# A change to a kernel

A Trainium2 kernel in raw Bass. Each change is traced through the code before it is run; then its result is given, and at the end why.

## The kernel

This version passes the check below. Parts that the changes do not touch are left out, as marked.

~~~python
from contextlib import ExitStack
import concourse.bass as bass
from concourse import mybir
F32 = mybir.dt.float32
F32R = mybir.dt.float32r
ALU = mybir.AluOpType
ACT = mybir.ActivationFunctionType
AX_X = mybir.AxisListType.X
P = 128
def gated_xattn_moe(nc, x, ctx, g_xattn, g_ffn, Wq, bq, Wk, bk, Wv, bv, Wo, bo,
                    Wg, bg, W1, b1, W2, b2, out):
    B, NQ, D = x.shape
    _, NK, KD = ctx.shape
    HEADS = 16
    HD = D // HEADS
    SCALE = float(HD) ** -0.5
    LN_EPS, GATE_EPS = 1e-5, 1e-12
    KT = 12
    KP = NK // KT
    HQ = HEADS * NQ
    HALF = HQ // 2
    SIDE = P // 2
    CR = KD + 1
    GT = 4
    NG = KT // GT
    CK = GT * KP
    MT = HQ // P
    MN = MT * NG
    PAIRS = HEADS // 2
    PQ = 2 * NQ
    VW = 32
    J, R = 4, 2
    TOK = B * NQ
    TT = TOK // P
    NE, HID = W1.shape[0], W1.shape[2]
    SL = HID // P
    NU = NE * SL
    CH = TOK // HALF
# ... lines 39 to 45 stand in the diff
            return stack.enter_context(nc.sbuf_tensor(name, shape, dt))
        def psum(name, shape):
            return stack.enter_context(nc.psum_tensor(name, shape, F32))
        def sem(name):
            return stack.enter_context(nc.semaphore(name))
        x1_dram = nc.dram_tensor("x1_scratch", [TOK, D], F32, kind="Internal").ap()
        scores_ps = psum("scores_ps", [P, 2, 2, 512])
        prep_ps = psum("prep_ps", [P, 2, 512])
        pv_ps = psum("pv_ps", [P, 512])
        misc_ps = psum("misc_ps", [P, 512])
        ident = sb("ident", [P, P])
# ... lines 57 to 64 left out
        wo = sb("wo", [P, D])
        gate_in = sb("gate_in", [P, 2])
        gate_tanh = sb("gate_tanh", [P, 2])
        bo_b = sb("bo_b", [NQ, D])
        bo_gated = sb("bo_gated", [NQ, D])
        wg = sb("wg", [P, NE])
# ... lines 71 to 83 stand in the diff
        ctxT = sb("ctxT", [CR, KT, KP])
        key_h = sb("key_h", [P, KT, KP], F32R)
        key_l = sb("key_l", [P, KT, KP], F32R)
        maxT = sb("maxT", [MT, P], F32R)
        keys = sb("keys", [P, 2, 2, 2, KT, KP], F32R)
# ... lines 89 to 95 left out
        val_all = sb("val_all", [P, 2, KT, PAIRS, VW])
# ... lines 97 to 100 left out
        x1 = [sb(f"x1_{k}", [NQ, D]) for k in range(2)]
# ... lines 102 to 107 left out
        xn2 = sb("xn2", [NQ, D])
# ... lines 109 to 112 left out
        heads = sb("heads", [NQ, D])
        headsT = sb("headsT", [P, NQ])
# ... lines 115 to 123 stand in the diff
        lmax = sb("lmax", [P, TT])
        lexp = sb("lexp", [P, TT, NE])
# ... lines 126 to 139 stand in the diff
        x1_loaded = sem("x1_loaded")
# ... lines 141 to 144 left out
        tanh_ready = sem("tanh_ready")
# ... lines 146 to 152 stand in the diff
        ln_rstd = [sem(f"ln{n}_rstd") for n in (1, 2)]
        ln_done = [sem(f"ln{n}_done") for n in (1, 2)]
        xn_transposed = sem("xn_transposed")
        xnT_copied = sem("xnT_copied")
# ... lines 157 to 172 left out
        maxT_ready = sem("maxT_ready")
# ... lines 174 to 176 left out
        scored = sem("scored")
        exp_done = sem("exp_done")
        pv_done = sem("pv_done")
        acc_copied = sem("acc_copied")
        acc_transposed = sem("acc_transposed")
        den_ready = sem("den_ready")
        heads_ready = sem("heads_ready")
# ... lines 184 to 187 left out
        x1_ready = sem("x1_ready")
# ... lines 189 to 196 stand in the diff
        gates_transposed = sem("gates_transposed")
# ... lines 198 to 207 stand in the diff
        x1_b = x1_dram.rearrange("(b q) d -> b q d", q=NQ)
# ... lines 209 to 227 left out
        def _(sp):
            sp.dma_start(x_res[0][:], x[0]).then_inc(x_res_loaded[0], 16)
            sp.dma_start(nat[0][:, :, 0:KD], ctx_v[0]).then_inc(nat_loaded[0], 16)
            sp.wait_ge(early_loaded, EARLY_LOADS * 16)
            sp.wait_ge(nat_loaded[0], 16)
            sp.dma_start(x_res[1][:], x[1]).then_inc(x_res_loaded[1], 16)
            sp.dma_start(nat[1][:, :, 0:KD], ctx_v[1]).then_inc(nat_loaded[1], 16)
            for dst, src in ((gate_in[:, 0:1], row(g_xattn).to_broadcast([P, 1])),
# ... lines 236 to 243 stand in the diff
                sp.dma_start(nat[k][:, :, 0:KD], ctx_v[b]).then_inc(nat_loaded[k], 16)
            def copy_keys(b, k):
                sp.wait_ge(k_l_ready, NG * b + NG)
                if not (isinstance(b, int) and b < 2):
                    sp.wait_ge(scored, KT * b - KT)
                halves = (slice(0, SIDE), slice(SIDE, P))
# ... lines 250 to 272 left out
            def main(b, k, ahead, more):
                c, m = b + 1, 1 - k
                if more:
                    load_ctx(b + 3, m)
                if ahead >= 1:
                    copy_keys(c, m)
                if not is_first(b):
                    store(b - 1, m)
                if more:
# ... lines 282 to 300 stand in the diff
            for n in range(4):
                sp.wait_ge(y_ready, n + 1)
                tiles = slice(4 * n, min(4 * n + 4, TT))
                sp.dma_start(out_tok[:, tiles], tok[:, tiles]).then_inc(out_stored, 16)
            sp.wait_ge(out_stored, 64)
        @block.gpsimd
        def _(pool):
# ... lines 308 to 370 left out
            for n, rows in ((0, slice(SIDE, P)), (1, slice(0, SIDE))):
# ... lines 372 to 375 left out
                nc.gpsimd.memset(val[k][:, :, :, HD * 2:VW], 1.0).then_inc(ones_ready, 1)
# ... lines 377 to 387 stand in the diff
                    residual_bias(b + 1, 1 - k, is_first(b))
# ... lines 389 to 402 stand in the diff
                             (wk_rows[0:KD, :], Wk), (wk_rows[KD:CR, :], row(bk)),
                             (wv_rows[0:KD, :], Wv), (wv_rows[KD:CR, :], row(bv))):
                act.dma_start(dst, src).then_inc(early_loaded, 16)
# ... lines 406 to 436 left out
            def finish_acc(b):
                act.wait_ge(pv_done, KT * b + KT)
                nc.scalar.activation(acc[:].rearrange("p r a q -> p (r a q)"), pv_ps[:, 0:R * PQ],
                                     ACT.Copy).then_inc(acc_copied, 1)
            def finish_heads(b):
                act.wait_ge(heads_transposed, b + 1)
                nc.scalar.activation(headsT[:], misc_ps[:, 0:NQ], ACT.Copy).then_inc(headsT_copied, 1)
            def tokens_high(b):
                act.wait_ge(x2_transposed, b + 1)
                nc.scalar.activation(x2_h[:, bass.ds(b * NQ, NQ)], misc_ps[:, 0:NQ], ACT.Copy
                                     ).then_inc(x2_h_ready, 1)
# ... lines 448 to 457 left out
            act.wait_ge(late_loaded, LATE_LOADS * 16)
# ... lines 459 to 466 stand in the diff
            copy_max(0)
            copy_q(1)
            key_high(1, 2)
            def main(b, k, ahead):
                c, d, m, first = b + 1, b + 2, 1 - k, is_first(b)
                for t in range(KT):
                    act.wait_ge(scored, KT * b + t + 1)
                    if not (first and t < 2):
                        act.wait_ge(pv_done, KT * b + t - 1)
                    nc.scalar.activation(prob[t % 2][:].rearrange("p (n q) -> p n q", n=2),
                                         scores_ps[0:KP, t % 2, :, 0:HALF], ACT.Exp,
                                         scale=SCALE).then_inc(exp_done, 1)
# ... lines 479 to 494 left out
                    if ahead >= 2:
# ... lines 496 to 498 left out
                            copy_xnT(d)
# ... lines 500 to 521 stand in the diff
            def norm_stats(n, src, b):
                nc.vector.bn_stats(stats[n][:], src).then_inc(ln_stats[n], 1)
                dve.wait_ge(ln_stats[n], b + 1)
            def norm_var(n):
                nc.vector.bn_aggr(mean_var[n][:], stats[n][:]).then_inc(ln_var[n], 1)
            def norm_apply(n, dst, src, b):
                dve.wait_ge(ln_rstd[n], b + 1)
                nc.vector.tensor_scalar(dst, src, mean_var[n][:, 0:1], rstd[n][:], ALU.subtract, ALU.mult
                                        ).then_inc(ln_done[n], 1)
            def key_low(b, g):
                dve.wait_ge(k_h_ready, NG * b + g + 1)
                tiles = slice(GT * g, GT * g + GT)
# ... lines 534 to 549 left out
            def normalise(b):
                v = misc_ps[0:NQ, :].rearrange("q (r a j w) -> q r a j w", r=R, a=2, j=J)
                dve.wait_ge(acc_transposed, b + 1)
                nc.vector.reciprocal(den_inv[:].rearrange("q (n a) -> q n a", a=1),
                                     misc_ps[0:NQ, :].rearrange("q (n w) -> q n w", w=VW)[:, :, 2 * HD:2 * HD + 1]
                                     ).then_inc(den_ready, 1)
                dve.wait_ge(den_ready, b + 1)
                for a in range(2):
                    for r in range(R):
                        o = heads[:].rearrange("q (r j a d) -> q r a j d", r=R, j=J, a=2)[:, r, a]
                        d = den_inv[:].rearrange("q (r a j w) -> q r a j w", r=R, a=2, w=1)[:, r, a]
                        ins = nc.vector.tensor_tensor(o, v[:, r, a, :, HD * a:HD * a + HD],
                                                      d.to_broadcast([NQ, J, HD]), ALU.mult)
                ins.then_inc(heads_ready, 1)
            def residual(b, k):
                dve.wait_ge(projected, b + 1)
                dve.wait_ge(x_bo_ready, b + 1)
                nc.vector.scalar_tensor_tensor(out=x1[k][:], in0=misc_ps[0:NQ, 0:D], scalar=gate_tanh[0:NQ, 0:1],
                                               in1=x_bo[k][:], op0=ALU.mult, op1=ALU.add).then_inc(x1_ready, 1)
                dve.wait_ge(x1_ready, b + 1)
                norm_stats(1, x1[k][:], b)
            def tokens_low(b):
                dve.wait_ge(x2_h_ready, b + 1)
                cols = bass.ds(b * NQ, NQ)
                nc.vector.tensor_tensor(x2_l[:, cols], misc_ps[:, 0:NQ], x2_h[:, cols].bitcast(F32), ALU.subtract
                                        ).then_inc(x2_l_ready, 1)
# ... lines 576 to 599 left out
            nc.vector.tensor_scalar(bo_gated[:], bo_b[:], gate_tanh[0:NQ, 0:1], None, ALU.mult).then_inc(bo_ready, 1)
# ... lines 601 to 604 left out
            dve.wait_ge(late_loaded, LATE_LOADS * 16)
# ... lines 606 to 615 stand in the diff
                    if not first:
                        if t == 5:
                            residual(b - 1, m)
                            if ahead == 0:
# ... lines 620 to 625 stand in the diff
                        if ahead >= 1 and 1 <= t <= 7:
                            if t == 7 and n == 1 and ahead >= 2:
                                load_stats(d, k)
                            reduce_chunk(c, NG * (t - 1) + n)
                            if t == 5 and n == 0 and not first:
                                norm_var(1)
# ... lines 632 to 637 left out
                    if ahead >= 2:
                        if t == 8:
                            norm_apply(0, xn[:], x_res[k][:], d)
                        if t == 10:
                            key_low(d, 0)
                            key_low(d, 1)
# ... lines 644 to 706 stand in the diff
                w = min(4, TT - 4 * n)
                tiles = tok[:, 4 * n:4 * n + w, :].rearrange("p t d -> p (t d)")
                nc.vector.scalar_tensor_tensor(out=tiles, in0=scores_ps[:, n // 2, n % 2, 0:w * P],
                                               scalar=gate_tanh[:, 1:2], in1=tiles,
                                               op0=ALU.mult, op1=ALU.add).then_inc(y_ready, 1)
        @block.tensor
        def _(pe):
            mm = nc.tensor.matmul
# ... lines 715 to 789 left out
            def value_tile(b, k, t, first):
# ... lines 791 to 795 left out
                for r in range(R):
                    for j in range(J):
                        p = J * r + j
                        last = mm(pv_ps[VW * j:VW * j + VW, r * PQ:(r + 1) * PQ], val[k][:, t, p, :],
# ... lines 800 to 802 left out
            def transpose_acc(b):
                for r in range(R):
                    for a in range(2):
                        n = 2 * r + a
                        last = nc.tensor.transpose(misc_ps[0:NQ, n * P:(n + 1) * P], acc[:, r, a, :], ident[:])
                last.then_inc(acc_transposed, 1)
            def transpose_heads(b):
                nc.tensor.transpose(misc_ps[:, 0:NQ], heads[:], ident[0:NQ, 0:NQ]).then_inc(heads_transposed, 1)
# ... lines 811 to 816 stand in the diff
            pe.wait_ge(ones_ready, 2)
            ctx_transpose(0, 0, 0)
            ctx_transpose(0, 0, 1)
            pe.wait_ge(ln_done[0], 1)
# ... lines 821 to 827 left out
            for n in range(MN):
# ... lines 829 to 834 left out
                mm(scores_ps[:, (n % 4) // 2, n % 2, 0:CK],
                   q_h[0][:].rearrange("p h q -> p (h q)")[:, n // NG * P:(n // NG + 1) * P],
                   key_h[:, GT * g:GT * g + GT, :], start=True, stop=True).then_inc(max_scored, 1)
# ... lines 838 to 842 left out
                        ctx_transpose(1, 1, g)
# ... lines 844 to 850 stand in the diff
            project_keys(1, 1)
            transpose_xn(1)
            pe.wait_ge(xnT_copied, 3)
            pe.wait_ge(neg_max_ready, 1)
            max_row(0)
            pe.wait_ge(maxT_ready, 1)
# ... lines 857 to 859 left out
            def main(b, k, ahead):
                c, d, m, first = b + 1, b + 2, 1 - k, is_first(b)
                for t in range(KT):
# ... lines 863 to 873 left out
                    if not first:
                        if t == 2:
                            pe.wait_ge(acc_copied, b)
                            if ahead >= 1:
# ... lines 878 to 883 stand in the diff
                            pe.wait_ge(ln_done[1], b)
                            if ahead >= 1:
                                pe.wait_ge(val_copied, NG * c + NG)
                    if ahead == 1 and t == 8:
                        ready_for_max(b, first)
                    if ahead >= 2 and t == 10:
                        pe.wait_ge(ln_done[0], d + 1)
# ... lines 891 to 906 left out
                    if ahead >= 2:
# ... lines 908 to 916 left out
                        if t == 11:
                            project_q(d)
# ... lines 919 to 990 stand in the diff
                                               sumT[:, t * P:(t + 1) * P], ident[:])
                last.then_inc(y_transposed, 1)
# ... lines 993 to 1012 left out
~~~

## The check

Each version is built for the chip and then run in the instruction-level simulator with its race detector on. The run must end, and the outputs must be finite and agree with the reference within bounds. A version can fail by a data race, a semaphore race, a deadlock, NaN or inf, wrong values, a read of memory that it has not written, or a refusal by the build. The simulator fills memory that was never written with NaN and refuses most reads of bytes that still belong to an earlier tile.

## Change 1, to the kernel above

~~~diff
--- before.py
+++ after.py
@@ -39,7 +39,11 @@
     TOP = 2
     VALUE_STEPS = (0, 5, 6)
     GATE_STEPS = 19
-    EARLY_LOADS, LATE_LOADS = 6, 9
+    GATED = TT // 2
+    SLOTS = 4
+    LAG = 3
+    STAGES = 3
+    EARLY_LOADS, LATE_LOADS = 6, 8
     assert KT * KP == NK and MT * P == HQ and TT * P == TOK and CH * HALF == TOK and D == P
     with ExitStack() as stack:
         def sb(name, shape, dt=F32):
@@ -71,13 +75,10 @@
         wg_h = sb("wg_h", [P, NE], F32R)
         wg_l = sb("wg_l", [P, NE], F32R)
         bg_b = sb("bg_b", [P, NE])
-        w1 = sb("w1", [P, NE, HID])
-        b1_rows = sb("b1_rows", [NU, P])
-        b1_c = sb("b1_c", [P, NU])
-        w2 = sb("w2", [P, NU, D])
-        b2_r = sb("b2_r", [2 * NE, D])
-        b2_h = sb("b2_h", [2 * NE, D], F32R)
-        b2_l = sb("b2_l", [2 * NE, D], F32R)
+        w1_h = sb("w1_h", [P, NE, HID], F32R)
+        w1_l = sb("w1_l", [P, NE, HID], F32R)
+        b_rows = sb("b_rows", [NU + NE, P])
+        b_cols = sb("b_cols", [P, NU + NE])
         lower = sb("lower", [P, NE, NE])
         expert_pick = sb("expert_pick", [2 * NE, NE, P], F32R)
         nat = [sb(f"nat{k}", [KP, KT, CR]) for k in range(2)]
@@ -115,9 +116,18 @@
         x2_h = sb("x2_h", [P, TOK], F32R)
         x2_l = sb("x2_l", [P, TOK], F32R)
         keys_flat = keys[:].rearrange("p a b c t n -> p (a b c t n)")
-        w1_h = keys_flat[:, 0:NE * HID].rearrange("p (e h) -> p e h", e=NE)
-        w1_l = keys_flat[:, NE * HID:2 * NE * HID].rearrange("p (e h) -> p e h", e=NE)
+        w2_hl = keys_flat[:, 0:2 * NU * D].rearrange("p (e a s d) -> p e a s d", e=NE, a=2, s=SL)
+        w2_early = 2 * KT * KP * 2 // (2 * HID)
+        gelu_hl = keys_flat[:, 2 * NU * D:2 * NU * D + 2 * SLOTS * HALF]
+        gelu_h, gelu_l = (gelu_hl[:, n * SLOTS * HALF:(n + 1) * SLOTS * HALF].rearrange("p (s q) -> p s q", s=SLOTS)
+                          for n in range(2))
+        val0_flat = val_all[:, 0].rearrange("p t a d -> p (t a d)")
+        gelu = val0_flat[:, 0:SLOTS * HALF].rearrange("p (s q) -> p s q", s=SLOTS)
+        scaled_out = val0_flat[:, SLOTS * HALF:(SLOTS + 2) * HALF].rearrange("p (s q) -> p s q", s=2)
+        gate_rows = val_all[:, 1].rearrange("p t a d -> p (t a d)")[:, 0:2 * HALF].rearrange("p (s q) -> p s q", s=2)
+        gate_hl = sb("gate_hl", [P, TT, 2 * NE], F32R)
         tok = sb("tok", [P, TT, D])
+        stage = tok[:].rearrange("p t d -> p (t d)")[:, 0:STAGES * HID].rearrange("p (n h) -> p n h", n=STAGES)
         sumT = sb("sumT", [P, TOK])
         gT2 = sb("gT2", [2 * NE, TOK], F32R)
         logit = sb("logit", [P, TT, NE])
@@ -126,14 +136,11 @@
         lsum = sb("lsum", [P, TT])
         gates = sb("gates", [P, TT, NE])
         rank = sb("rank", [P, TT, NE])
-        cmp_gt = sumT[:, 0:HALF * 2].rearrange("p (t n) -> p t n", t=TT)
-        cmp_eq = sumT[:, HALF * 2:].rearrange("p (t n) -> p t n", t=TT)
-        gate_hl = key_h[:].rearrange("p t n -> p (t n)")[:, 0:TT * 2 * NE].rearrange("p (t e) -> p t e", t=TT)
-        gelu, gated = (val_all[:, k].rearrange("p t a d -> p (t a d)")[:, 0:3 * HALF]
-                       .rearrange("p (n q) -> p n q", n=3) for k in range(2))
+        cmp_gt = sumT[:, HALF * 2:HALF * 3].rearrange("p (t n) -> p t n", t=GATED)
+        cmp_eq = sumT[:, HALF * 3:].rearrange("p (t n) -> p t n", t=GATED)
         early_loaded = sem("early_loaded")
         late_loaded = sem("late_loaded")
-        w_loaded = sem("w_loaded")
+        stage_loaded = [sem(f"stage_loaded{n}") for n in range(STAGES)]
         nat_loaded = [sem(f"nat_loaded{k}") for k in range(2)]
         x_res_loaded = [sem(f"x_res_loaded{k}") for k in range(2)]
         x1_stored = [sem(f"x1_stored{k}") for k in range(2)]
@@ -146,7 +153,7 @@
         weights_split = sem("weights_split")
         wq_ready = sem("wq_ready")
         bo_ready = sem("bo_ready")
-        b1_transposed = sem("b1_transposed")
+        b_transposed = sem("b_transposed")
         ln_stats = [sem(f"ln{n}_stats") for n in (1, 2)]
         ln_var = [sem(f"ln{n}_var") for n in (1, 2)]
         ln_eps = [sem(f"ln{n}_eps") for n in (1, 2)]
@@ -189,8 +196,8 @@
         x2_transposed = sem("x2_transposed")
         x2_h_ready = sem("x2_h_ready")
         x2_l_ready = sem("x2_l_ready")
-        w1_h_ready = sem("w1_h_ready")
-        w1_split = sem("w1_split")
+        w_h_ready = sem("w_h_ready")
+        w_split = sem("w_split")
         logits_done = sem("logits_done")
         gate_step = sem("gate_step")
         gate_exp = sem("gate_exp")
@@ -198,10 +205,13 @@
         gates_copied = sem("gates_copied")
         hidden_done = sem("hidden_done")
         gelu_done = sem("gelu_done")
+        gelu_h_ready = sem("gelu_h_ready")
+        gelu_l_ready = sem("gelu_l_ready")
         spread_done = sem("spread_done")
-        gated_done = sem("gated_done")
+        spread_copied = sem("spread_copied")
+        multiplied = sem("multiplied")
+        scaled = sem("scaled")
         summed = sem("summed")
-        sum_copied = sem("sum_copied")
         y_transposed = sem("y_transposed")
         y_ready = sem("y_ready")
         ctx_v = ctx.rearrange("b (p t) c -> b p t c", t=KT)
@@ -236,8 +246,7 @@
                              (gate_in[:, 1:2], row(g_ffn).to_broadcast([P, 1])),
                              (bo_b[:], row(bo).to_broadcast([NQ, D])),
                              (wo[:], Wo), (wg[:], Wg), (bg_b[:], row(bg).to_broadcast([P, NE])),
-                             (b1_rows[:], b1.rearrange("e (s p) -> (e s) p", p=P)),
-                             (b2_r[0:NE, :], b2), (b2_r[NE:2 * NE, :], b2)):
+                             (b_rows[0:NU, :], b1.rearrange("e (s p) -> (e s) p", p=P)), (b_rows[NU:, :], b2)):
                 sp.dma_start(dst, src).then_inc(late_loaded, 16)
             def load_ctx(b, k):
                 sp.wait_ge(ctx_transposed, NG * b - NG)
@@ -282,19 +291,36 @@
                     load_x(b + 3, m)
                 if ahead >= 1:
                     place_max(c, m)
+            def load_weights(i):
+                if i >= STAGES:
+                    sp.wait_ge(w_split, i - STAGES + 1)
+                src = W1[i:i + 1].rearrange("e d (s h) -> d (e s) h", s=SL) if i < NE else \
+                    W2[i - NE:i - NE + 1].rearrange("e (s p) d -> p (e s) d", p=P)
+                sp.dma_start(stage[:, i % STAGES].rearrange("p (s h) -> p s h", s=SL), src
+                             ).then_inc(stage_loaded[i % STAGES], 16)
             load_ctx(2, 0)
             copy_keys(0, 0)
             place_max(0, 0)
             load_x(2, 0)
             main(0, 0, 2, True)
-            sp.dma_start(w1[:], W1.rearrange("e d h -> d e h")).then_inc(w_loaded, 16)
-            sp.dma_start(w2[:], W2.rearrange("e (s p) d -> p (e s) d", p=P)).then_inc(w_loaded, 16)
+            for i in range(STAGES):
+                load_weights(i)
             with sp.Fori(0, (B - 4) // 2) as i:
                 main(2 * i + 1, 1, 2, True)
                 main(2 * i + 2, 0, 2, True)
-            for b in range(B - 3, B):
-                main(b, b % 2, min(2, B - 1 - b), False)
+            main(B - 3, 1, 2, False)
+            for i in range(3, 6):
+                load_weights(i)
+            main(B - 2, 0, 1, False)
+            for i in range(6, 9):
+                load_weights(i)
+            main(B - 1, 1, 0, False)
+            for i in range(9, 14):
+                load_weights(i)
             store(B - 1, 1)
+            for i in range(14, 2 * NE):
+                load_weights(i)
+            sp.wait_ge(w_split, 2 * NE)
             for k in range(2):
                 sp.wait_ge(x1_stored[k], 16 * (B // 2))
             sp.dma_start(tok[:], x1_tok).then_inc(x1_loaded, 16)
@@ -377,11 +403,23 @@
             pool.wait_ge(ones_ready, 8)
             pool.wait_ge(bo_ready, 1)
             residual_bias(0, 0, True)
+            def split_weights(i):
+                n = i % STAGES
+                high, low = (w1_h[:, i], w1_l[:, i]) if i < NE else \
+                    (w2_hl[:, i - NE, a].rearrange("p s d -> p (s d)") for a in range(2))
+                pool.wait_ge(stage_loaded[n], 16 * (i // STAGES + 1))
+                nc.gpsimd.tensor_copy(high, stage[:, n]).then_inc(w_h_ready, 1)
+                pool.wait_ge(w_h_ready, i + 1)
+                nc.gpsimd.tensor_tensor(out=low, in0=stage[:, n], in1=high.bitcast(F32),
+                                        op=ALU.subtract).then_inc(w_split, 1)
             def main(b, k, ahead):
                 if ahead >= 1:
                     if not is_first(b):
                         pool.wait_ge(scored, KT * b)
                     diagonals(b + 1, 1 - k)
+                if isinstance(b, int) and b >= B - 3:
+                    for e in (0, 1, 2) if b == B - 3 else (3, 4, 5) if b == B - 2 else (6, 7):
+                        split_weights(e)
                 if not is_first(b):
                     root(1, b)
                 if ahead >= 1:
@@ -389,14 +427,14 @@
                 if ahead >= 2:
                     root(0, b + 3)
             batches(pool, main)
+            pool.wait_ge(scored, KT * (B - 1))
+            for e in range(4):
+                split_weights(NE + e)
             root(1, B)
-            pool.wait_ge(scored, KT * B)
-            pool.wait_ge(w_loaded, 32)
-            for e in range(NE):
-                nc.gpsimd.tensor_copy(w1_h[:, e], w1[:, e]).then_inc(w1_h_ready, 1)
-                pool.wait_ge(w1_h_ready, e + 1)
-                nc.gpsimd.tensor_tensor(out=w1_l[:, e], in0=w1[:, e], in1=w1_h[:, e].bitcast(F32),
-                                        op=ALU.subtract).then_inc(w1_split, 1)
+            for e in range(4, NE):
+                if e == w2_early:
+                    pool.wait_ge(scored, KT * B)
+                split_weights(NE + e)
         @block.scalar
         def _(act):
             for dst, src in ((wq[:, 0, :], Wq), (bq_c[:, 0:1], column(bq)),
@@ -459,8 +497,8 @@
             nc.scalar.activation(gate_tanh[:], gate_in[:], ACT.Tanh).then_inc(tanh_ready, 1)
             for g in range(NG):
                 copy_ctx(1, g)
-            act.wait_ge(b1_transposed, 1)
-            nc.scalar.activation(b1_c[:], misc_ps[:, 0:NU], ACT.Copy).then_inc(xnT_copied, 1)
+            act.wait_ge(b_transposed, 1)
+            nc.scalar.activation(b_cols[:], misc_ps[:, 0:NU + NE], ACT.Copy).then_inc(xnT_copied, 1)
             key_high(1, 0)
             key_high(1, 1)
             copy_xnT(1)
@@ -500,22 +538,41 @@
                         if t == 11:
                             key_high(d, 2)
                             copy_q(d)
+                if ahead == 1:
+                    gate_exps(0)
+            def gate_exps(part):
+                act.wait_ge(gate_step, GATE_STEPS * part + 3)
+                tiles = slice(GATED * part, GATED * part + GATED)
+                nc.scalar.activation(lexp[:, tiles], logit[:, tiles], ACT.Exp).then_inc(gate_exp, 1)
             batches(act, main)
-            finish_acc(B - 1)
-            finish_heads(B - 1)
-            tokens_high(B - 1)
-            act.wait_ge(gate_step, 3)
-            nc.scalar.activation(lexp[:], logit[:], ACT.Exp).then_inc(gate_exp, 1)
-            with act.Fori(0, CH) as n:
+            def gelu_high(n, u):
+                act.wait_ge(gelu_done, NU * n + u + 1)
+                if not (isinstance(n, int) and NU * n + u < SLOTS):
+                    act.wait_ge(multiplied, NU * n + u + 1 - SLOTS)
+                nc.scalar.activation(gelu_h[:, u % SLOTS, :], gelu[:, u % SLOTS, :], ACT.Copy
+                                     ).then_inc(gelu_h_ready, 1)
+            def chunk(n):
+                begin = isinstance(n, int)
+                if begin:
+                    finish_acc(B - 1)
                 for u in range(NU):
                     act.wait_ge(hidden_done, NU * n + u + 1)
-                    if u >= 3:
-                        act.wait_ge(gated_done, NU * n + u - 2)
-                    nc.scalar.activation(gelu[:, u % 3, :], scores_ps[:, (u % 4) // 2, u % 2, 0:HALF], ACT.Gelu,
-                                         bias=b1_c[:, u:u + 1]).then_inc(gelu_done, 1)
-                act.wait_ge(summed, NU * n + NU)
-                nc.scalar.activation(sumT[:, bass.ds(n * HALF, HALF)], pv_ps[:, 0:HALF],
-                                     ACT.Copy).then_inc(sum_copied, 1)
+                    if not (begin and u < SLOTS):
+                        act.wait_ge(gelu_l_ready, NU * n + u + 1 - SLOTS)
+                    nc.scalar.activation(gelu[:, u % SLOTS, :], scores_ps[:, (u % 4) // 2, u % 2, 0:HALF], ACT.Gelu,
+                                         bias=b_cols[:, u:u + 1]).then_inc(gelu_done, 1)
+                    if not (begin and u == 0):
+                        gelu_high(n, u - 1)
+                    if begin and u == 1:
+                        finish_heads(B - 1)
+                    if begin and u == 4:
+                        tokens_high(B - 1)
+                    if begin and u == 8:
+                        gate_exps(1)
+            chunk(0)
+            with act.Fori(1, CH) as n:
+                chunk(n)
+            gelu_high(CH - 1, NU - 1)
         @block.vector
         def _(dve):
             H0, H1 = slice(0, SIDE), slice(SIDE, P)
@@ -606,10 +663,8 @@
             nc.vector.tensor_copy(expert_pick[:], sumT[0:2 * NE, 0:NE * P].rearrange("g (e p) -> g e p", e=NE)
                                   ).then_inc(weights_split, 1)
             nc.vector.tensor_copy(wg_h[:], wg[:]).then_inc(weights_split, 1)
-            nc.vector.tensor_copy(b2_h[:], b2_r[:]).then_inc(weights_split, 1)
-            dve.wait_ge(weights_split, 3)
+            dve.wait_ge(weights_split, 2)
             nc.vector.tensor_tensor(wg_l[:], wg[:], wg_h[:].bitcast(F32), ALU.subtract).then_inc(weights_split, 1)
-            nc.vector.tensor_tensor(b2_l[:], b2_r[:], b2_h[:].bitcast(F32), ALU.subtract).then_inc(weights_split, 1)
             def main(b, k, ahead):
                 c, d, m, first = b + 1, b + 2, 1 - k, is_first(b)
                 for t in range(KT):
@@ -620,6 +675,8 @@
                                 norm_var(1)
                         if t == 6:
                             norm_apply(1, xn2[:], x1[m][:], b - 1)
+                    if ahead == 0 and t == 4:
+                        copy_gates(0, lambda n: prep_ps[:, n])
                     for n in range(NG):
                         if t == 2 and n == 2 and not first:
                             normalise(b - 1)
@@ -644,63 +701,125 @@
                         if t == 11:
                             key_low(d, 2)
                             split_q(d)
+                if ahead == 1:
+                    for i in range(GATE_STEPS):
+                        gate(0, i)
+            def gate(part, i):
+                if i == 0:
+                    dve.wait_ge(logits_done, part + 1)
+                else:
+                    dve.wait_ge(gate_step, GATE_STEPS * part + i)
+                t = slice(GATED * part, GATED * part + GATED)
+                lo, ex, ga, ra, ma, su = (v[:, t] for v in (logit, lexp, gates, rank, lmax, lsum))
+                def over_experts(v):
+                    return v.rearrange("p (t a) -> p t a", a=1).to_broadcast([P, GATED, NE])
+                if i == 0:
+                    ins = nc.vector.tensor_tensor(
+                        lo, misc_ps[:, 0:GATED * NE].rearrange("p (t e) -> p t e", e=NE),
+                        bg_b[:].rearrange("p (a e) -> p a e", a=1).to_broadcast([P, GATED, NE]), ALU.add)
+                elif i == 1:
+                    ins = nc.vector.reduce_max(ma, lo, AX_X)
+                elif i == 2:
+                    ins = nc.vector.tensor_tensor(lo, lo, over_experts(ma), ALU.subtract)
+                elif i == 3:
+                    dve.wait_ge(gate_exp, part + 1)
+                    ins = nc.vector.reduce_sum(su, ex, AX_X)
+                elif i == 4:
+                    ins = nc.vector.reciprocal(ma, su)
+                elif i == 5:
+                    ins = nc.vector.tensor_tensor(ga, ex, over_experts(ma), ALU.mult)
+                elif i in (6, 7):
+                    other = ga.rearrange("p t (a f) -> p t a f", a=1).to_broadcast([P, GATED, NE, NE])
+                    mine = ga.rearrange("p t (e a) -> p t e a", a=1).to_broadcast([P, GATED, NE, NE])
+                    ins = nc.vector.tensor_tensor(
+                        (cmp_gt if i == 6 else cmp_eq).rearrange("p t (e f) -> p t e f", f=NE),
+                        other, mine, ALU.is_gt if i == 6 else ALU.is_equal)
+                elif i == 8:
+                    ins = nc.vector.tensor_tensor(
+                        cmp_eq, cmp_eq, lower[:].rearrange("p e f -> p (e f)").rearrange("p (a n) -> p a n", a=1)
+                        .to_broadcast([P, GATED, NE * NE]), ALU.mult)
+                elif i == 9:
+                    ins = nc.vector.tensor_tensor(cmp_gt, cmp_gt, cmp_eq, ALU.add)
+                elif i == 10:
+                    ins = nc.vector.reduce_sum(ra, cmp_gt.rearrange("p t (e f) -> p t e f", f=NE), AX_X)
+                elif i == 11:
+                    ins = nc.vector.tensor_scalar(ra, ra, TOP - 0.5, None, ALU.is_lt)
+                elif i == 12:
+                    ins = nc.vector.tensor_tensor(ga, ga, ra, ALU.mult)
+                elif i == 13:
+                    ins = nc.vector.reduce_sum(su, ga, AX_X)
+                elif i == 14:
+                    ins = nc.vector.tensor_scalar(su, su, GATE_EPS, None, ALU.max)
+                elif i == 15:
+                    ins = nc.vector.reciprocal(ma, su)
+                elif i == 16:
+                    ins = nc.vector.tensor_tensor(ga, ga, over_experts(ma), ALU.mult)
+                elif i == 17:
+                    ins = nc.vector.tensor_copy(gate_hl[:, t, 0:NE], ga)
+                else:
+                    ins = nc.vector.tensor_tensor(gate_hl[:, t, NE:2 * NE], ga, gate_hl[:, t, 0:NE].bitcast(F32),
+                                                  ALU.subtract)
+                ins.then_inc(gate_step, 1)
+            def copy_gates(part, bank):
+                for n in range(2):
+                    first, w = (GATED * part + 4 * n) * P, (4, GATED - 4)[n] * P
+                    dve.wait_ge(gates_transposed, 2 * part + n + 1)
+                    nc.vector.tensor_copy(gT2[:, first:first + w], bank(n)[0:2 * NE, 0:w]).then_inc(gates_copied, 1)
             batches(dve, main)
-            normalise(B - 1)
-            residual(B - 1, 1)
-            norm_var(1)
-            norm_apply(1, xn2[:], x1[1][:], B - 1)
-            tokens_low(B - 1)
-            steps = [0]
-            def step(ins):
-                steps[0] += 1
-                ins.then_inc(gate_step, 1)
-                dve.wait_ge(gate_step, steps[0])
-            def over_experts(v):
-                return v.rearrange("p (t a) -> p t a", a=1).to_broadcast([P, TT, NE])
-            dve.wait_ge(logits_done, 1)
-            step(nc.vector.tensor_tensor(logit[:], misc_ps[:, 0:TT * NE].rearrange("p (t e) -> p t e", e=NE),
-                                         bg_b[:].rearrange("p (a e) -> p a e", a=1).to_broadcast([P, TT, NE]),
-                                         ALU.add))
-            step(nc.vector.reduce_max(lmax[:], logit[:], AX_X))
-            step(nc.vector.tensor_tensor(logit[:], logit[:], over_experts(lmax[:]), ALU.subtract))
-            dve.wait_ge(gate_exp, 1)
-            step(nc.vector.reduce_sum(lsum[:], lexp[:], AX_X))
-            step(nc.vector.reciprocal(lmax[:], lsum[:]))
-            step(nc.vector.tensor_tensor(gates[:], lexp[:], over_experts(lmax[:]), ALU.mult))
-            other = gates[:].rearrange("p t (a f) -> p t a f", a=1).to_broadcast([P, TT, NE, NE])
-            mine = gates[:].rearrange("p t (e a) -> p t e a", a=1).to_broadcast([P, TT, NE, NE])
-            gt = cmp_gt.rearrange("p t (e f) -> p t e f", f=NE)
-            eq = cmp_eq.rearrange("p t (e f) -> p t e f", f=NE)
-            step(nc.vector.tensor_tensor(gt, other, mine, ALU.is_gt))
-            step(nc.vector.tensor_tensor(eq, other, mine, ALU.is_equal))
-            step(nc.vector.tensor_tensor(cmp_eq, cmp_eq,
-                                         lower[:].rearrange("p e f -> p (e f)").rearrange("p (a n) -> p a n", a=1)
-                                         .to_broadcast([P, TT, NE * NE]), ALU.mult))
-            step(nc.vector.tensor_tensor(cmp_gt, cmp_gt, cmp_eq, ALU.add))
-            step(nc.vector.reduce_sum(rank[:], gt, AX_X))
-            step(nc.vector.tensor_scalar(rank[:], rank[:], TOP - 0.5, None, ALU.is_lt))
-            step(nc.vector.tensor_tensor(gates[:], gates[:], rank[:], ALU.mult))
-            step(nc.vector.reduce_sum(lsum[:], gates[:], AX_X))
-            step(nc.vector.tensor_scalar(lsum[:], lsum[:], GATE_EPS, None, ALU.max))
-            step(nc.vector.reciprocal(lmax[:], lsum[:]))
-            step(nc.vector.tensor_tensor(gates[:], gates[:], over_experts(lmax[:]), ALU.mult))
-            step(nc.vector.tensor_copy(gate_hl[:, :, 0:NE], gates[:]))
-            step(nc.vector.tensor_tensor(gate_hl[:, :, NE:2 * NE], gates[:], gate_hl[:, :, 0:NE].bitcast(F32),
-                                         ALU.subtract))
-            for n in range(4):
-                w = min(4, TT - 4 * n) * P
-                dve.wait_ge(gates_transposed, n + 1)
-                nc.vector.tensor_copy(gT2[:, 512 * n:512 * n + w], prep_ps[0:2 * NE, n % 2, 0:w]
-                                      ).then_inc(gates_copied, 1)
-            with dve.Fori(0, CH) as n:
+            def gelu_low(n, u):
+                dve.wait_ge(gelu_h_ready, NU * n + u + 1)
+                nc.vector.tensor_tensor(gelu_l[:, u % SLOTS, :], gelu[:, u % SLOTS, :],
+                                        gelu_h[:, u % SLOTS, :].bitcast(F32), ALU.subtract).then_inc(gelu_l_ready, 1)
+            def scale(n, e, cols):
+                dve.wait_ge(multiplied, SL * (NE * n + e + 1))
+                dve.wait_ge(spread_copied, NE * n + e + 1)
+                if not (isinstance(n, int) and NE * n + e < 2):
+                    dve.wait_ge(summed, NE * n + e - 1)
+                out_e = (pv_ps, misc_ps)[e % 2][:, 0:HALF]
+                nc.vector.scalar_tensor_tensor(out=scaled_out[:, e % 2, :], in0=out_e,
+                                               scalar=b_cols[:, NU + e % NE:NU + e % NE + 1],
+                                               in1=gate_rows[:, e % 2, :], op0=ALU.add, op1=ALU.mult).then_inc(scaled, 1)
+            def add(n, e, cols):
+                dve.wait_ge(scaled, NE * n + e + 1)
+                if e == 0:
+                    ins = nc.vector.tensor_copy(sumT[:, cols], scaled_out[:, 0, :])
+                else:
+                    ins = nc.vector.tensor_tensor(sumT[:, cols], sumT[:, cols], scaled_out[:, e % 2, :], ALU.add)
+                ins.then_inc(summed, 1)
+            def copy_spread(n, e):
+                dve.wait_ge(spread_done, NE * n + e + 1)
+                nc.vector.tensor_copy(gate_rows[:, e % 2, :], prep_ps[:, e % 2, 0:HALF]).then_inc(spread_copied, 1)
+            def chunk(n):
+                begin = isinstance(n, int)
+                tokens = bass.ds(n * HALF, HALF)
                 for u in range(NU):
-                    dve.wait_ge(gelu_done, NU * n + u + 1)
-                    if u % SL == 0:
-                        dve.wait_ge(spread_done, NE * n + u // SL + 1)
-                    if u >= 3:
-                        dve.wait_ge(summed, NU * n + u - 2)
-                    nc.vector.tensor_tensor(gated[:, u % 3, :], prep_ps[:, (u // SL) % 2, 0:HALF], gelu[:, u % 3, :],
-                                            ALU.mult).then_inc(gated_done, 1)
+                    if begin and u == 0:
+                        normalise(B - 1)
+                    if begin and u == 1:
+                        residual(B - 1, 1)
+                        norm_var(1)
+                    if begin and u == 3:
+                        norm_apply(1, xn2[:], x1[1][:], B - 1)
+                    if begin and u == NU - 1:
+                        copy_gates(1, lambda n: scores_ps[:, 0, n])
+                    gelu_low(n, u)
+                    if begin and u == 4:
+                        tokens_low(B - 1)
+                    e = (u - SL - 1) // SL if u % SL == 1 else (u - SL - 2) // SL
+                    cols = tokens if e >= 0 else bass.ds(n * HALF - HALF, HALF)
+                    if u % SL == 1 and not (begin and e < 0):
+                        scale(n, e, cols)
+                    if u % SL == 2 and not (begin and e < 0):
+                        add(n, e, cols)
+                    if u % SL == 3:
+                        copy_spread(n, u // SL)
+                    if begin and 5 <= u < 5 + GATE_STEPS:
+                        gate(1, u - 5)
+            chunk(0)
+            with dve.Fori(1, CH) as n:
+                chunk(n)
+            scale(CH, -1, None)
+            add(CH, -1, slice(TOK - HALF, TOK))
             dve.wait_ge(x1_loaded, 16)
             for n in range(4):
                 dve.wait_ge(y_transposed, n + 1)
@@ -811,6 +930,20 @@
             def project(b):
                 pe.wait_ge(headsT_copied, b + 1)
                 mm(misc_ps[0:NQ, 0:D], headsT[:], wo[:], start=True, stop=True).then_inc(projected, 1)
+            def make_logits(part):
+                for t in range(GATED):
+                    o = misc_ps[:, t * NE:(t + 1) * NE]
+                    cols = slice((GATED * part + t) * P, (GATED * part + t + 1) * P)
+                    mm(o, x2_h[:, cols], wg_h[:], start=True, stop=False)
+                    mm(o, x2_h[:, cols], wg_l[:], start=False, stop=False)
+                    last = mm(o, x2_l[:, cols], wg_h[:], start=False, stop=True)
+                last.then_inc(logits_done, 1)
+            def transpose_gates(part, bank):
+                for t in range(GATED):
+                    last = nc.tensor.transpose(bank(t // 4)[0:2 * NE, (t % 4) * P:(t % 4 + 1) * P],
+                                               gate_hl[:, GATED * part + t, :].bitcast(F32), ident[:])
+                    if t in (3, GATED - 1):
+                        last.then_inc(gates_transposed, 1)
             def transpose_x2(b):
                 nc.tensor.transpose(misc_ps[:, 0:NQ], xn2[:], ident[0:NQ, 0:NQ]).then_inc(x2_transposed, 1)
             pe.wait_ge(consts_ready, 1)
@@ -844,7 +977,8 @@
                 if n == 10:
                     pe.wait_ge(late_loaded, LATE_LOADS * 16)
                     pe.wait_ge(val_copied, NG)
-                    nc.tensor.transpose(misc_ps[:, 0:NU], b1_rows[:], ident[0:NU, 0:NU]).then_inc(b1_transposed, 1)
+                    nc.tensor.transpose(misc_ps[:, 0:NU + NE], b_rows[:], ident[0:NU + NE, 0:NU + NE]
+                                        ).then_inc(b_transposed, 1)
             project_keys(1, 0)
             pe.wait_ge(xnT_copied, 2)
             pe.wait_ge(ln_done[0], 2)
@@ -878,6 +1012,7 @@
                                 pe.wait_ge(val_copied, NG * c + 1)
                             else:
                                 pe.wait_ge(x2_l_ready, b - 1)
+                                pe.wait_ge(gate_step, 1)
                         if t == 3:
                             pe.wait_ge(heads_ready, b)
                         if t == 7:
@@ -919,72 +1054,94 @@
                             project_keys(d, 2)
                     if ahead >= 1 and t == 8:
                         max_row(c)
+                    if ahead == 1 and t == 9:
+                        pe.wait_ge(maxT_ready, c + 1)
+                        pe.wait_ge(weights_split, 3)
+                        make_logits(0)
+                    if ahead == 0 and t == 3:
+                        pe.wait_ge(gate_step, GATE_STEPS)
+                        transpose_gates(0, lambda n: prep_ps[:, n])
             batches(pe, main)
             value_tile(B - 1, 1, KT - 1, False)
-            pe.wait_ge(acc_copied, B)
-            pe.wait_ge(x2_l_ready, B - 1)
-            transpose_acc(B - 1)
-            pe.wait_ge(heads_ready, B)
-            transpose_heads(B - 1)
-            project(B - 1)
-            pe.wait_ge(ln_done[1], B)
-            transpose_x2(B - 1)
-            pe.wait_ge(x2_l_ready, B)
-            pe.wait_ge(weights_split, 5)
-            for t in range(TT):
-                o = misc_ps[:, t * NE:(t + 1) * NE]
-                mm(o, x2_h[:, t * P:(t + 1) * P], wg_h[:], start=True, stop=False)
-                mm(o, x2_h[:, t * P:(t + 1) * P], wg_l[:], start=False, stop=False)
-                last = mm(o, x2_l[:, t * P:(t + 1) * P], wg_h[:], start=False, stop=True)
-            last.then_inc(logits_done, 1)
-            pe.wait_ge(gate_step, GATE_STEPS)
+            def hidden(n, u):
+                e, s = u // SL, u % SL
+                tokens = bass.ds(n * HALF, HALF)
+                o = scores_ps[:, (u % 4) // 2, u % 2, 0:HALF]
+                wh = w1_h[:, e, s * P:(s + 1) * P]
+                mm(o, wh, x2_h[:, tokens], start=True, stop=False)
+                mm(o, wh, x2_l[:, tokens], start=False, stop=False)
+                mm(o, w1_l[:, e, s * P:(s + 1) * P], x2_h[:, tokens], start=False, stop=True
+                   ).then_inc(hidden_done, 1)
+            def second(n, u):
+                e = (u // SL) % NE
+                pe.wait_ge(gelu_l_ready, NU * n + u + 1)
+                if isinstance(n, int) and n == 0 and u % SL == 0:
+                    pe.wait_ge(w_split, NE + e + 1)
+                    if e == 0:
+                        pe.wait_ge(acc_copied, B)
+                    if e == 1:
+                        pe.wait_ge(gate_step, GATE_STEPS + 1)
+                if u % SL == 0 and not (isinstance(n, int) and NE * n + e < 2):
+                    pe.wait_ge(scaled, NE * n + e - 1)
+                o = (pv_ps, misc_ps)[e % 2][:, 0:HALF]
+                s = u % SLOTS
+                high, low = (w2_hl[:, e, a, u % SL, :] for a in range(2))
+                mm(o, high, gelu_h[:, s, :], start=(u % SL == 0), stop=False)
+                mm(o, high, gelu_l[:, s, :], start=False, stop=False)
+                mm(o, low, gelu_h[:, s, :], start=False, stop=(u % SL == SL - 1)
+                   ).then_inc(multiplied, 1)
+            def chunk(n):
+                begin = isinstance(n, int)
+                for u in range(NU):
+                    if not (begin and u < 4):
+                        pe.wait_ge(gelu_done, NU * n + u - 3)
+                    if u % SL == 0 and not (begin and u < 2 * SL):
+                        pe.wait_ge(spread_copied, NE * n + u // SL - 1)
+                    if begin:
+                        if u == 0:
+                            pe.wait_ge(gates_copied, 2)
+                            pe.wait_ge(w_split, NE)
+                            pe.wait_ge(acc_copied, B)
+                            pe.wait_ge(x2_l_ready, B - 1)
+                        if u == 1:
+                            pe.wait_ge(heads_ready, B)
+                        if u == 4:
+                            pe.wait_ge(ln_done[1], B)
+                        if u == 6:
+                            pe.wait_ge(x2_l_ready, B)
+                    hidden(n, u)
+                    if u % SL == 0:
+                        mm(prep_ps[:, (u // SL) % 2, 0:HALF], expert_pick[:, u // SL, :],
+                           gT2[:, bass.ds(n * HALF, HALF)], start=True, stop=True).then_inc(spread_done, 1)
+                    if begin:
+                        if u == 0:
+                            transpose_acc(B - 1)
+                        if u == 1:
+                            transpose_heads(B - 1)
+                        if u == 2:
+                            project(B - 1)
+                        if u == 4:
+                            transpose_x2(B - 1)
+                        if u == 6:
+                            make_logits(1)
+                    if not (begin and u < LAG):
+                        second(n, u - LAG)
+                if begin:
+                    pe.wait_ge(gelu_done, NU - 2)
+                    pe.wait_ge(gate_step, 2 * GATE_STEPS)
+                    transpose_gates(1, lambda n: scores_ps[:, 0, n])
+                    pe.wait_ge(gates_copied, 4)
+            chunk(0)
+            with pe.Fori(1, CH) as n:
+                chunk(n)
             for n in range(4):
-                if n >= 2:
-                    pe.wait_ge(gates_copied, n - 1)
-                w = min(4, TT - 4 * n)
-                for t in range(4 * n, 4 * n + w):
-                    last = nc.tensor.transpose(prep_ps[0:2 * NE, n % 2, (t % 4) * P:(t % 4 + 1) * P],
-                                               gate_hl[:, t, :].bitcast(F32), ident[:])
-                last.then_inc(gates_transposed, 1)
-            pe.wait_ge(gates_copied, 4)
-            pe.wait_ge(w1_split, NE)
-            pe.wait_ge(w_loaded, 32)
-            with pe.Fori(0, CH) as n:
-                tokens = bass.ds(n * HALF, HALF)
-                def hidden(u):
-                    e, s = u // SL, u % SL
-                    o = scores_ps[:, (u % 4) // 2, u % 2, 0:HALF]
-                    wh = w1_h[:, e, s * P:(s + 1) * P]
-                    mm(o, wh, x2_h[:, tokens], start=True, stop=False)
-                    mm(o, wh, x2_l[:, tokens], start=False, stop=False)
-                    mm(o, w1_l[:, e, s * P:(s + 1) * P], x2_h[:, tokens], start=False, stop=True
-                       ).then_inc(hidden_done, 1)
-                def accumulate(u):
-                    mm(pv_ps[:, 0:HALF], w2[:, u, :], gated[:, u % 3, :], start=False, stop=(u == NU - 1)
-                       ).then_inc(summed, 1)
-                for u in range(NU):
-                    if u >= 4:
-                        pe.wait_ge(gelu_done, NU * n + u - 3)
-                    if u % SL == 0 and u >= 2 * SL:
-                        pe.wait_ge(gated_done, NU * n + u - SL)
-                    if u == 2:
-                        pe.wait_ge(gelu_done, NU * n + 1)
-                    hidden(u)
-                    if u % SL == 0:
-                        e = u // SL
-                        mm(prep_ps[:, e % 2, 0:HALF], expert_pick[:, e, :], gT2[:, tokens],
-                           start=True, stop=True).then_inc(spread_done, 1)
-                    if u == 2:
-                        mm(pv_ps[:, 0:HALF], b2_h[:], gT2[:, tokens], start=True, stop=False)
-                        mm(pv_ps[:, 0:HALF], b2_l[:], gT2[:, tokens], start=False, stop=False)
-                    if u >= 2:
-                        pe.wait_ge(gated_done, NU * n + u - 1)
-                        accumulate(u - 2)
-                for u in (NU - 2, NU - 1):
-                    pe.wait_ge(gated_done, NU * n + u + 1)
-                    accumulate(u)
-            for n in range(4):
-                pe.wait_ge(sum_copied, min(4, (4 * n + 4) * P // HALF + 1))
+                if n < 2:
+                    pe.wait_ge(gelu_done, CH * NU)
+                    pe.wait_ge(summed, NE * (CH - 1))
+                if n == 2:
+                    for u in range(-LAG, 0):
+                        second(CH, u)
+                    pe.wait_ge(summed, NE * CH)
                 w = min(4, TT - 4 * n)
                 for t in range(4 * n, 4 * n + w):
                     last = nc.tensor.transpose(scores_ps[:, n // 2, n % 2, (t % 4) * P:(t % 4 + 1) * P],
~~~

### Trace

1. The diff, hunk by hunk.
 - Constants: GATED, SLOTS=4, LAG=3, STAGES=3; LATE_LOADS 9 to 8.
 - SBUF: `w1`, `w2`, `b1_*`, `b2_*` go; `w1_h`, `w1_l`, `b_rows`, `b_cols`, `gate_hl` come.
 - Views: `w2_hl` and `gelu_hl` in `keys`; `gelu`, `scaled_out`, `gate_rows` in `val_all`; `stage` in `tok`; `cmp_gt`/`cmp_eq` in the upper half of `sumT`.
 - Semaphores: `stage_loaded`, `w_split`, `gelu_h_ready`, `gelu_l_ready`, `multiplied`, `scaled`, `spread_copied`.
 - SP: 16 staged weight loads. Pool: 16 splits spread over the last batches.
 - ACT: `gate_exps` in two parts, `chunk`. DVE: `gate` in two parts, `copy_gates`, `chunk`. PE: `make_logits`, `transpose_gates`, `hidden`, `second`, `chunk`, a new tail.

2. Shapes. The old `cmp_gt` needs 2*HALF = TT*NE*NE. With `n == 10`, `[MT, P]` and the ragged fourth tile, NQ=56, HALF=448, TOK=1792, TT=14, NE=8, B=32, CH=4 fit every printed equation. `u % SL == 3` and STAGES*HID <= 1792 give HID=512, SL=4, NU=32. These are inferred, as the inputs are not printed. `stage` takes 1536 of 1792; `gelu` plus `scaled_out` 2688 of 3072; `gate_rows` 896. `keys` holds 96*KP; 8192+3584=11776 needs KP of at least 123. KP is not printed; GT*KP in one bank allows up to 128. New comparisons: GATED*64=448=HALF, exact.

3. Space: 8192 words leave and 8192 come; the small tiles give -544+392. It shrinks.

4. Late loads: two gates, bo, wo, wg, bg, b1, b2 make 8, matching the constant. `b_rows[NU:]` starts at partition 32 and its 40 rows transpose into `misc_ps[:, 0:40]`. `weights_split` rises at expert_pick, wg_h, wg_l: 3, as PE waits.

5. Weight staging: can SP and Pool lock? Load i waits `w_split >= i-2`. Loads 0..2 follow batch 0. Pool splits 0..2 in B-3, 3..5 in B-2, 6..7 in B-1. SP issues 3..5 after its B-3 (needing 1..3), 6..8 after B-2 (4..6), 9..13 after B-1 (7..11). Pool then splits 8..11, whose loads precede `store(B-1, 1)`, so `root(1, B)` is reached. Loads 14 and 15 follow that store and need 12 and 13. No cycle. Each slot semaphore has one DMA in flight, and Pool waits `16 * (i // STAGES + 1)`, the full count the Trainium skill's DMA page requires.

6. Does W2 overwrite live keys? One expert is 1024 words, and `w2_early` counts the experts within 48*KP words, half of `keys`: 5 or 6. Experts below it are split after `scored >= KT*(B-1)`, when B-2 (k=0) has been scored; the others wait `scored >= KT*B`. That is safe if the first axis of `keys` is k; the lines that index it are left out. `gelu_hl` lies in the other half and is written only after `hidden_done`, which follows all scores on PE. `tok` is reloaded after `w_split >= 16`.

7. First gate half. PE at B-2, t=9, waits `maxT_ready >= c+1`, then writes `misc_ps`. `copy_max(c)` sits in left-out ACT lines, so its step cannot be checked. DVE runs gate(0, 0..18) after its B-2 loop, with ACT's exp between values 3 and 4. PE waits `gate_step >= 1` before reusing `misc_ps` at B-1, t=2, and 19 before transposing into `prep_ps` at t=3; DVE copies at t=4. Normalise, needed by `heads_ready` at t=3, comes at DVE t=2, earlier. No cycle among the printed lines.

8. Chunk 0 by hand: does the tail of batch B-1 deadlock against the units?
 - PE u=0 needs `acc_copied` (ACT's first act), then transposes acc. DVE normalises before gelu_low(0), so PE u=1 gets `heads_ready`.
 - ACT u=1 gives gelu_high(0), then headsT; PE u=2 projects; DVE u=1 takes residual.
 - DVE u=3 applies the norm before gelu_low(3), which needs hidden 4; PE u=4 waits that norm. Good.
 - ACT u=4 makes tokens_high; DVE u=4 does gelu_low(4), fed by ACT u=5, then tokens_low; PE u=6 waits it and makes logits.
 - second(0,3) closes at PE u=6, so scale(0,0) at DVE u=5 gets multiplied=4, then gate(1,0) raises gate_step to 20. PE u=7 needs 20 before writing `misc_ps` for expert 1.
 - ACT u=8 waits gate_step 22 after gelu_high(7); DVE reaches it at u=7, after gelu_low(7). Good.
 - Gate steps finish at u=23.

9. End of chunk 0: PE waits gelu_done 30, freeing scores banks 0 and 1 (units 28, 29), and gate_step 38. DVE copies at u=31 before gelu_low(31), after gelu_low(30), fed by ACT u=31 and hidden 32, which PE issued already. PE's second(0,28) needs gelu_l 29. It moves on.

10. Middle chunk n: PE u=0..2 runs second for units 29..31; `(u // SL) % NE` gives 7 and `u % SLOTS` gives 1..3. DVE u=1 calls scale(n,-1): multiplied 32n, reached at PE u=2 after hidden(n,2), which supplies gelu_low(n,1) first. `e % 2` of -1 is 1, hence `misc_ps`; bias column NU+7. Right.

11. Slot reuse. `gelu` slot: `gelu_l_ready >= u-3`, so both readers of unit u-4 ended. `gelu_h`: `multiplied >= u-3`; gelu_l inherits it through `gelu_h_ready`. `scaled_out`: `summed` of e-2. Output banks: `scaled` of e-2. `prep_ps`: `spread_copied` of e-2. `gate_rows` is rewritten at u=11 for e=2, after add(0) waited on scale(0).

12. Does add(e) read `sumT` before add(e-1) ends? The Trainium skill's vector page warns that a same-engine read after write is not safe without a semaphore. add(e) waits for scale(e)'s increment, and scale(e) stands after add(e-1) on DVE, whose queue the PSUM page calls strict FIFO. The increment fires at completion, so add(e-1) is behind it. Closed through that intervening instruction.

13. Legality: scale has one PSUM tensor, one SBUF tensor and a [P,1] pointer scalar. Pool touches SBUF only. F32R halves are each written as F32R by their producers.

14. Tail: PE transposes tiles 0..7 (columns below 1024, chunks 0..2) after summed 24 and gelu_done 128. At n=2 it issues the last three seconds, DVE's scale(CH,-1) sees 128, add fills columns 1344..1791, and summed 32 frees the rest. ACT's gelu_high(3,31) follows its loop, feeding DVE's last gelu_low.

15. Weighing. The riskiest new accesses are W2 into half of `keys` during batch B-1, guarded by `pool.wait_ge(scored, KT * (B - 1))`, and the `maxT_ready` wait at t=9, whose producer is unseen. No printed line fails: slots, banks and counts agree on the first, middle and last trips. The forecast is a pass, with the residual risk in a hang or race at those two places.

Verdict before the run: it passes the check (chance of passing: 77 in 100).

### Result

The version passed the check.

## Why change 1 passed

A near version failed with a data race:

~~~text
RaceCondition: Single-core race (core 0)
WRITE(val_all) without proper synchronization with prior op READ(val_all) which is PE instruction #6349, but this WRITE is only synchronized with PE instructions through #6344.
Prior Instruction I-4306 :  PE Matmult out=[dt.float32@pv_ps_set+112:[[512, 32], [1, 112]]] in=[dt.float32@prob0_set+448:[[896, 125], [1, 112]], dt.float32@val_all_set+2688:[[6144, 125], [1, 32]]] start_tensor_calc=False stop_tensor_calc=False tile_size=(128, 32) tile_position=(0, 0) 
[cut]
~~~

From that version to this one:

~~~diff
--- before.py
+++ after.py
@@ -126,6 +126,5 @@
         scaled_out = val0_flat[:, SLOTS * HALF:(SLOTS + 2) * HALF].rearrange("p (s q) -> p s q", s=2)
         gate_rows = val_all[:, 1].rearrange("p t a d -> p (t a d)")[:, 0:2 * HALF].rearrange("p (s q) -> p s q", s=2)
-        gate_hl = val0_flat[:, (SLOTS + 2) * HALF:(SLOTS + 2) * HALF + TT * 2 * NE].bitcast(F32R) \
-            .rearrange("p (t e) -> p t e", t=TT)
+        gate_hl = sb("gate_hl", [P, TT, 2 * NE], F32R)
         tok = sb("tok", [P, TT, D])
         stage = tok[:].rearrange("p t d -> p (t d)")[:, 0:STAGES * HID].rearrange("p (n h) -> p n h", n=STAGES)
@@ -802,4 +801,6 @@
                     if begin and u == 3:
                         norm_apply(1, xn2[:], x1[1][:], B - 1)
+                    if begin and u == NU - 1:
+                        copy_gates(1, lambda n: scores_ps[:, 0, n])
                     gelu_low(n, u)
                     if begin and u == 4:
@@ -815,6 +816,4 @@
                     if begin and 5 <= u < 5 + GATE_STEPS:
                         gate(1, u - 5)
-                if begin:
-                    copy_gates(1, lambda n: scores_ps[:, 0, n])
             chunk(0)
             with dve.Fori(1, CH) as n:
~~~

The easiest place to break was the memory of the first half of the gates. `gate(0, i)` runs on DVE after its loop of batch B-2, held by `logits_done`, which PE raises at t == 9, and by `gate_exp`. ACT runs `gate_exps(0)` after its loop, whose last printed wait, `pv_done >= KT * b + 10`, covers value tiles 0 to 9. No printed wait there covers tiles 10 and 11, which PE still reads from `val_all[:, 0]`.

The near version put `gate_hl` at `(SLOTS + 2) * HALF` = 6*448 = 2688 of that half. The message's read, `val_all_set+2688`, is tile 10, pair 4 (10*256 + 4*32), the fifth matmul of tile 10. If ids are consecutive, #6344 stands just before that tile's first matmul, as the waits predict. The writer is cut off; it is likely `gate(0, 17)`, since `gate_hl` is the overlay that starts at 2688.

`gate_hl = sb("gate_hl", [P, TT, 2 * NE], F32R)` removes the shared bytes. The other hunk touches no byte of `val_all`: it moves `copy_gates(1, ...)` ahead of `gelu_low(0, 31)`, which needs `gelu_high(0, 31)`, which ACT runs only after `hidden(1, 0)`, which PE issues only after `gates_copied >= 4`; with the copy left after the loop, those waits would form a cycle. The overlays that stay are written later: `gelu` after `finish_acc(B - 1)` has waited `pv_done >= KT * B`, `scaled_out` and `gate_rows` after `normalise(B - 1)`. The deciding rule, from the message and the code: an overlay's write needs a wait covering the old data's last read.

On a chip. No chip run of this version is shown, and a pass in the simulator leaves that open.

The trace in hindsight. Steps 8 and 9 decided most: they followed chunk 0 by hand, and step 9 rightly placed `copy_gates` before `gelu_low(31)`. Yet no step compared the overlays of `val_all` with the value tiles that PE still reads; step 3 only counted `gate_hl` as 392 words with two others, and step 11 checked slot reuse among the new buffers alone. So the near version's race lay outside the trace. Step 6 rested on the unseen index of `keys`, and step 7 on the unseen `copy_max(c)`; the simulator pass settles both for the simulator. The message's 125 partitions give KP = 125, so `w2_early` is 6000 // 1024 = 5.

To carry over. When a change starts a stage before the batch ends and lays its buffers over that batch's data, take each overlay's first write and check that its waits cover the last read of the old data, not only the stage's own inputs.
